# Pacing of the Pool engine's row gathers: an added wait on the per-slot landing semaphores inside `gather_pass`

A Trainium2 kernel in raw Bass, reviewed for correctness before it was run.

## The reference

~~~python
import numpy as np
import jax
import jax.numpy as jnp
def _softmax(x, axis=-1):
    return jax.nn.softmax(x, axis=axis)
def _gelu(x):
    return jax.nn.gelu(x, approximate=True)
def _silu(x):
    return jax.nn.silu(x)
def _sigmoid(x):
    return jax.nn.sigmoid(x)
def _layernorm(x, axis=-1, eps=1e-05):
    m = jnp.mean(x, axis=axis, keepdims=True)
    v = jnp.var(x, axis=axis, keepdims=True)
    return (x - m) / jnp.sqrt(v + eps)
def _scatter_add(tgt, idx, src, axis=0):
    return tgt.at[idx].add(src)
def _segment_sum(src, seg, n):
    return jax.ops.segment_sum(src, seg, n)
kernel_name = 'mk_gnn_preln_d4_gnn_r16_058497'
def setup_inputs(seed: int=0):
    np.random.seed(seed)
    _w = jnp.asarray
    def _rec_inputs():
        import jax
        import jax.numpy as jnp
        _gk = jax.random.key(seed)
        x = -0.000202 + 1 * jax.random.normal(jax.random.fold_in(_gk, 1), (6250, 128), jnp.float32)
        src = jax.random.randint(jax.random.fold_in(_gk, 2), (100000,), 0, 6250, jnp.int32)
        dst = jnp.minimum((6250 * jax.random.uniform(jax.random.fold_in(_gk, 3), (100000,)) ** 2.0).astype(jnp.int32), 99999)
        _o = jnp.argsort(dst, stable=True)
        src = src[_o]
        dst = dst[_o]
        edge_attr_16 = -1.02531e-05 + 0.999808 * jax.random.normal(jax.random.fold_in(_gk, 12), (100000, 16), jnp.float32)
        return (x, src, dst, edge_attr_16)
    x, src, dst, edge_attr_16 = _rec_inputs()
    def _L0_gnn_setup():
        import jax, jax.numpy as jnp
        import numpy as np
        N_NODES = 3125
        N_EDGES = 50000
        DIM = 128
        HEADS = 8
        DK = DIM // HEADS
        SQRT_DK = float(np.sqrt(DK))
        key = jax.random.key(seed)
        ks = jax.random.split(key, 12)
        inp = {'h': jax.random.normal(ks[0], (N_NODES, DIM), jnp.float32), 'src': jax.random.randint(ks[1], (N_EDGES,), 0, N_NODES, jnp.int32), 'dst': jax.random.randint(ks[2], (N_EDGES,), 0, N_NODES, jnp.int32), 'Wk': jax.random.normal(ks[3], (DIM, DIM), jnp.float32) / np.sqrt(DIM), 'bk': jnp.zeros((DIM,), jnp.float32), 'Wq': jax.random.normal(ks[4], (DIM, DIM), jnp.float32) / np.sqrt(DIM), 'bq': jnp.zeros((DIM,), jnp.float32), 'Wv': jax.random.normal(ks[5], (DIM, DIM), jnp.float32) / np.sqrt(DIM), 'bv': jnp.zeros((DIM,), jnp.float32), 'Wa': jax.random.normal(ks[6], (DIM, DIM), jnp.float32) / np.sqrt(DIM), 'ba': jnp.zeros((DIM,), jnp.float32), 'rel_att': jax.random.normal(ks[7], (HEADS, DK, DK), jnp.float32) / np.sqrt(DK), 'rel_msg': jax.random.normal(ks[8], (HEADS, DK, DK), jnp.float32) / np.sqrt(DK), 'rel_pri': jnp.ones((HEADS,), jnp.float32), 'skip': jnp.ones((1,), jnp.float32)}
        return inp
    _L0_gnn_all = _L0_gnn_setup()
    _L0_gnn_in = {k: v for k, v in _L0_gnn_all.items() if k in ('Wk', 'bk', 'Wq', 'bq', 'Wv', 'bv', 'Wa', 'ba', 'rel_att', 'rel_msg', 'rel_pri', 'skip')}
    del _L0_gnn_all
    def _L1_gnn_setup():
        import jax, jax.numpy as jnp
        import numpy as np
        N, E, C, EC, L = (3125, 37500, 128, 16, 4)
        LN_EPS = 1e-05
        key = jax.random.key(seed)
        ks = jax.random.split(key, 10)
        return {'x': jax.random.normal(ks[0], (N, C), jnp.float32), 'edge_attr': jax.random.normal(ks[1], (E, EC), jnp.float32), 'We': jax.random.normal(ks[2], (EC, C), jnp.float32) / np.sqrt(EC).astype(np.float32), 'be': jnp.zeros((C,), jnp.float32), 'W1': jax.random.normal(ks[3], (L, C, C), jnp.float32) / np.sqrt(C).astype(np.float32), 'b1': jnp.zeros((L, C), jnp.float32), 'W2': jax.random.normal(ks[4], (L, C, C), jnp.float32) / np.sqrt(C).astype(np.float32), 'b2': jnp.zeros((L, C), jnp.float32), 'gamma': jnp.ones((L, C), jnp.float32), 'beta': jnp.zeros((L, C), jnp.float32), 'edge_index': jax.random.randint(ks[5], (2, E), 0, N, dtype=jnp.int32)}
    _L1_gnn_all = _L1_gnn_setup()
    _L1_gnn_in = {k: v for k, v in _L1_gnn_all.items() if k in ('We', 'be', 'W1', 'b1', 'W2', 'b2', 'gamma', 'beta')}
    del _L1_gnn_all
    def _L2_gnn_setup():
        import jax, jax.numpy as jnp
        import numpy as np
        N_NODES = 6250
        N_FEAT = 128
        N_HID = 128
        N_EDGES = 100000
        def _gcn_conv(x, row, col, norm, W, b, n_nodes):
            h = x @ W
            msg = h[row] * norm[:, None]
            out = jax.ops.segment_sum(msg, col, num_segments=n_nodes)
            return out + b
        key = jax.random.key(seed)
        k1, k2, k3, k4 = jax.random.split(key, 4)
        x = jax.random.normal(k1, (N_NODES, N_FEAT), dtype=jnp.float32)
        edge_index = jax.random.randint(k2, (2, N_EDGES), 0, N_NODES, dtype=jnp.int64)
        W1 = jax.random.normal(k3, (N_FEAT, N_HID), dtype=jnp.float32) * (1.0 / np.sqrt(N_FEAT))
        b1 = jnp.zeros((N_HID,), dtype=jnp.float32)
        W2 = jax.random.normal(k4, (N_HID, N_HID), dtype=jnp.float32) * (1.0 / np.sqrt(N_HID))
        b2 = jnpis if False else jnp.zeros((N_HID,), dtype=jnp.float32)
        return {'x': x, 'edge_index': edge_index, 'W1': W1, 'b1': b1, 'W2': W2, 'b2': b2}
    _L2_gnn_all = _L2_gnn_setup()
    _L2_gnn_in = {k: v for k, v in _L2_gnn_all.items() if k in ('W1', 'b1', 'W2', 'b2')}
    del _L2_gnn_all
    def _L3_gnn_setup():
        import jax, jax.numpy as jnp
        import numpy as np
        N_NODES = 6250
        N_EDGES = 40000
        D_FEAT = 128
        key = jax.random.key(seed)
        k1, k2, k3, k4 = jax.random.split(key, 4)
        x = jax.random.normal(k1, (N_NODES, D_FEAT), dtype=jnp.float32)
        edge_index = jax.random.randint(k2, (2, N_EDGES), 0, N_NODES, dtype=jnp.int64)
        W = jax.random.normal(k3, (D_FEAT, D_FEAT), dtype=jnp.float32) / np.sqrt(D_FEAT)
        W_self = jax.random.normal(k4, (D_FEAT, D_FEAT), dtype=jnp.float32) / np.sqrt(D_FEAT)
        return {'x': x, 'edge_index': edge_index, 'W': W, 'W_self': W_self}
    _L3_gnn_all = _L3_gnn_setup()
    _L3_gnn_in = {k: v for k, v in _L3_gnn_all.items() if k in ('W', 'W_self')}
    del _L3_gnn_all
    return {'x': x, 'src': src, 'dst': dst, 'edge_attr_16': edge_attr_16, 'L0_gnn_Wk': _L0_gnn_in['Wk'], 'L0_gnn_bk': _L0_gnn_in['bk'], 'L0_gnn_Wq': _L0_gnn_in['Wq'], 'L0_gnn_bq': _L0_gnn_in['bq'], 'L0_gnn_Wv': _L0_gnn_in['Wv'], 'L0_gnn_bv': _L0_gnn_in['bv'], 'L0_gnn_Wa': _L0_gnn_in['Wa'], 'L0_gnn_ba': _L0_gnn_in['ba'], 'L0_gnn_rel_att': _L0_gnn_in['rel_att'], 'L0_gnn_rel_msg': _L0_gnn_in['rel_msg'], 'L0_gnn_rel_pri': _L0_gnn_in['rel_pri'], 'L0_gnn_skip': _L0_gnn_in['skip'], 'L1_gnn_We': _L1_gnn_in['We'], 'L1_gnn_be': _L1_gnn_in['be'], 'L1_gnn_W1': _L1_gnn_in['W1'], 'L1_gnn_b1': _L1_gnn_in['b1'], 'L1_gnn_W2': _L1_gnn_in['W2'], 'L1_gnn_b2': _L1_gnn_in['b2'], 'L1_gnn_gamma': _L1_gnn_in['gamma'], 'L1_gnn_beta': _L1_gnn_in['beta'], 'L2_gnn_W1': _L2_gnn_in['W1'], 'L2_gnn_b1': _L2_gnn_in['b1'], 'L2_gnn_W2': _L2_gnn_in['W2'], 'L2_gnn_b2': _L2_gnn_in['b2'], 'L3_gnn_W': _L3_gnn_in['W'], 'L3_gnn_W_self': _L3_gnn_in['W_self']}
def reference(x, src, dst, edge_attr_16, L0_gnn_Wk, L0_gnn_bk, L0_gnn_Wq, L0_gnn_bq, L0_gnn_Wv, L0_gnn_bv, L0_gnn_Wa, L0_gnn_ba, L0_gnn_rel_att, L0_gnn_rel_msg, L0_gnn_rel_pri, L0_gnn_skip, L1_gnn_We, L1_gnn_be, L1_gnn_W1, L1_gnn_b1, L1_gnn_W2, L1_gnn_b2, L1_gnn_gamma, L1_gnn_beta, L2_gnn_W1, L2_gnn_b1, L2_gnn_W2, L2_gnn_b2, L3_gnn_W, L3_gnn_W_self):
    import jax
    import jax.numpy as jnp
    def _L0_gnn_ref(h, src, dst, Wk, bk, Wq, bq, Wv, bv, Wa, ba, rel_att, rel_msg, rel_pri, skip):
        import jax, jax.numpy as jnp
        import numpy as np
        N_NODES = 3125
        N_EDGES = 50000
        DIM = 128
        HEADS = 8
        DK = DIM // HEADS
        SQRT_DK = float(np.sqrt(DK))
        N = h.shape[0]
        k = (h @ Wk + bk).reshape(N, HEADS, DK)
        q = (h @ Wq + bq).reshape(N, HEADS, DK)
        v = (h @ Wv + bv).reshape(N, HEADS, DK)
        k = jnp.einsum('nhi,hij->nhj', k, rel_att)
        v = jnp.einsum('nhi,hij->nhj', v, rel_msg)
        score = jnp.einsum('ehd,ehd->eh', q[dst], k[src]) * rel_pri / SQRT_DK
        smax = jax.ops.segment_max(score, dst, num_segments=N)
        e = jnp.exp(score - smax[dst])
        ssum = jax.ops.segment_sum(e, dst, num_segments=N)
        attn = e / ssum[dst]
        m = v[src] * attn[:, :, None]
        t = jax.ops.segment_sum(m, dst, num_segments=N).reshape(N, DIM)
        trans_out = t @ Wa + ba
        alpha = jax.nn.sigmoid(skip)
        new_h = trans_out * alpha + h * (1.0 - alpha)
        return new_h
    def _L1_gnn_ref(x, edge_attr, We, be, W1, b1, W2, b2, gamma, beta, edge_index):
        import jax, jax.numpy as jnp
        import numpy as np
        N, E, C, EC, L = (3125, 37500, 128, 16, 4)
        LN_EPS = 1e-05
        src = edge_index[0]
        dst = edge_index[1]
        ea = jax.nn.silu(edge_attr @ We + be)
        n = x.shape[0]
        for l in range(L):
            msg = jax.nn.relu(x[src] + ea)
            agg = jax.ops.segment_sum(msg, dst, num_segments=n)
            h = x + agg
            h = jax.nn.silu(h @ W1[l] + b1[l]) @ W2[l] + b2[l]
            y = x + h
            mu = y.mean(-1, keepdims=True)
            var = y.var(-1, keepdims=True)
            x = (y - mu) * jax.lax.rsqrt(var + LN_EPS) * gamma[l] + beta[l]
        return x
    def _L2_gnn_ref(x, edge_index, W1, b1, W2, b2):
        import jax, jax.numpy as jnp
        import numpy as np
        N_NODES = 6250
        N_FEAT = 128
        N_HID = 128
        N_EDGES = 100000
        def _gcn_conv(x, row, col, norm, W, b, n_nodes):
            h = x @ W
            msg = h[row] * norm[:, None]
            out = jax.ops.segment_sum(msg, col, num_segments=n_nodes)
            return out + b
        n = x.shape[0]
        loops = jnp.arange(n, dtype=edge_index.dtype)
        row = jnp.concatenate([edge_index[0], loops])
        col = jnp.concatenate([edge_index[1], loops])
        deg = jax.ops.segment_sum(jnp.ones_like(col, dtype=x.dtype), col, num_segments=n)
        dinv = jnp.where(deg > 0, jax.lax.rsqrt(deg), 0.0)
        norm = dinv[row] * dinv[col]
        h = jax.nn.relu(_gcn_conv(x, row, col, norm, W1, b1, n))
        out = jax.nn.relu(_gcn_conv(h, row, col, norm, W2, b2, n))
        return out
    def _L3_gnn_ref(x, edge_index, W, W_self):
        import jax, jax.numpy as jnp
        import numpy as np
        N_NODES = 6250
        N_EDGES = 40000
        D_FEAT = 128
        src = edge_index[0]
        tgt = edge_index[1]
        messages = jnp.take(x, src, axis=0) @ W
        aggr_out = jax.ops.segment_sum(messages, tgt, num_segments=x.shape[0])
        return aggr_out + x @ W_self
    edge_index = jnp.stack([src, dst])
    h = jnp.maximum(_layernorm(x, axis=-1), 0.0)
    x = x + _L0_gnn_ref(h, src, dst, L0_gnn_Wk, L0_gnn_bk, L0_gnn_Wq, L0_gnn_bq, L0_gnn_Wv, L0_gnn_bv, L0_gnn_Wa, L0_gnn_ba, L0_gnn_rel_att, L0_gnn_rel_msg, L0_gnn_rel_pri, L0_gnn_skip)
    h = jnp.maximum(_layernorm(x, axis=-1), 0.0)
    x = x + _L1_gnn_ref(h, edge_attr_16, L1_gnn_We, L1_gnn_be, L1_gnn_W1, L1_gnn_b1, L1_gnn_W2, L1_gnn_b2, L1_gnn_gamma, L1_gnn_beta, edge_index)
    h = jnp.maximum(_layernorm(x, axis=-1), 0.0)
    x = x + _L2_gnn_ref(h, edge_index, L2_gnn_W1, L2_gnn_b1, L2_gnn_W2, L2_gnn_b2)
    h = jnp.maximum(_layernorm(x, axis=-1), 0.0)
    x = x + _L3_gnn_ref(h, edge_index, L3_gnn_W, L3_gnn_W_self)
    return x
_drawn_inputs = setup_inputs
def setup_inputs(seed=0):
    import zlib
    import numpy as np
    out = dict(_drawn_inputs(seed))
    spreads = {'L0_gnn_bk': (0.0, 2.0),
     'L0_gnn_bq': (0.0, 0.8),
     'L0_gnn_bv': (0.0, 0.1),
     'L0_gnn_ba': (0.0, 0.1),
     'L0_gnn_rel_pri': (1.0, 0.6),
     'L1_gnn_be': (0.0, 0.414),
     'L1_gnn_b1': (0.0, 0.645),
     'L1_gnn_b2': (0.0, 0.538),
     'L1_gnn_gamma': (1.0, 0.2),
     'L1_gnn_beta': (0.0, 0.1),
     'L2_gnn_b1': (0.0, 0.1),
     'L2_gnn_b2': (0.0, 0.1)}
    factors = {'edge_attr_16': 2.849, 'L0_gnn_Wk': 4.489, 'L0_gnn_Wq': 5.658, 'L0_gnn_rel_att': 5.479}
    for name, (base, spread) in spreads.items():
        noise = np.random.default_rng([zlib.crc32(name.encode()), seed]).standard_normal(out[name].shape)
        drawn = base * np.exp(spread * noise) if base else spread * noise
        out[name] = jnp.asarray(drawn.astype(out[name].dtype))
    for name, factor in factors.items():
        out[name] = (out[name] * factor).astype(out[name].dtype)
    return out
~~~

## The kernel before

This version passed the check below.

Parts that the change does not touch are left out, as marked.

~~~python
from contextlib import ExitStack
import itertools
import numpy as np
import concourse.bass as bass
from concourse import mybir
def build_program(nc, t, out):
    f32, i32 = mybir.dt.float32, mybir.dt.int32
    ALU, ACT, AX = mybir.AluOpType, mybir.ActivationFunctionType, mybir.AxisListType
    ds = bass.ds
    P = 128
    N, D = t["x"].shape
    E, ED = t["edge_attr_16"].shape
    LAYERS = t["L1_gnn_W1"].shape[0]
    HEADS, DK = t["L0_gnn_rel_att"].shape[:2]
    J = 4
    CHUNK = J * P
    CHUNKS = -(-E // CHUNK)
    EP = CHUNKS * CHUNK
    WINDOWS = -(-N // P)
    NP = WINDOWS * P
    PAD_DST = NP - 1
    assert PAD_DST >= N
    STEPS = CHUNKS + WINDOWS - 1
    LAST = STEPS
    assert STEPS % 2 == 0 and CHUNKS % 4 == 0 and WINDOWS % 2 == 1
    RING = 7
    GROUP = 7
    assert CHUNKS % RING == 0 and WINDOWS % GROUP == 0
    FLAT = EP // P
    FH = J * HEADS
    AGGW = D + HEADS + 1
    COLS = D + HEADS + 1
    EPS = 1e-5
    FLOOR = -1.5e38
    CHUNK_, SLOT_, WIN_, GROUP_, END_ = (0, 255), (8, 7), (11, 63), (17, 7), (20, 1)
    UNROLL = 4
    BEFORE = 1
    ROWS = 2 * UNROLL
# ... lines 39 to 41 left out
    HALVES = ((0, 4), (4, 7))
    assert HALVES[-1][1] == GROUP
    N_ONEHOT = LAST + 2
    N_STEP = LAST + 1
    N_AGG = LAST
    ctx = ExitStack()
    with ctx:
        def sb(name, shape, dt=f32):
            return ctx.enter_context(nc.sbuf_tensor(name, shape, dt))
        def pb(name, shape, dt=f32):
            return ctx.enter_context(nc.psum_tensor(name, shape, dt))
        def sem(name):
            return ctx.enter_context(nc.semaphore(name))
        def dram(name, shape, dt=f32):
            return nc.dram_tensor(name, shape, dt).ap()
# ... lines 57 to 89 left out
        GROUP_WORDS = GROUP * D
# ... lines 91 to 239 left out
        idx_loaded = [sem("idx_loaded0"), sem("idx_loaded1")]
        rows_landed = [sem(f"rows_landed{r}") for r in range(RING)]
        gates_landed = [sem(f"gates_landed{r}") for r in range(RING)]
        values_landed = [sem(f"values_landed{r}") for r in range(RING)]
# ... lines 244 to 292 left out
        ea_copied = sem("ea_copied")
        waits_alone = {e: sem(f"waits_alone_{e}") for e in ("pe", "act", "dve", "pool", "sp")}
        out_stored = sem("out_stored")
        L1_PASS = 2
        CONV_PASS = L1_PASS + LAYERS
        LIN_PASS = CONV_PASS + 2
        GATE_TURNS = CHUNKS // UNROLL
        assert CHUNKS % UNROLL == 0 and UNROLL % 2 == 0 and GATE_TURNS < LAST // UNROLL
        sum_no = lambda k: k - 1
        N_ODD = LAST // 2 + 1
        onehot_no = lambda k, s: k * N_ONEHOT + s + (1 if isinstance(k, int) and k == 0 else N_ODD - N_ONEHOT + 1)
        GROUPS = WINDOWS // GROUP
# ... lines 305 to 380 left out
        ATTR_SPLIT = next(q for q in range(128, 0, -1) if E % q == 0 and q % 16 == 0) if E % 16 == 0 else 1
        full = (E // FLAT)
        rest = E - full * FLAT
        def loads_once():
            row = lambda a: a.partition_broadcast(P)
            col = lambda a: a.rearrange("(n a) -> n a", a=1)
            L = [
# ... lines 388 to 409 left out
        def _(sp):
# ... lines 411 to 454 left out
            sp.dma_start(steps_d.rearrange("(g p) -> p g", p=P), tabi[:, :]).then_inc(table_stored, 16)
            sp.wait_ge(table_stored, 16)
            sp.dma_start(steps[0:1, :], steps_d.rearrange("(a s) -> a s", a=1)).then_inc(steps_loaded, 16)
            sp.dma_start(tab_d[1].rearrange("(p w) d -> p (w d)", p=P),
                         score[:, :, :].rearrange("p c k -> p (c k)")[:, 0:WINDOWS * D]).then_inc(table_cleared, 16)
            def store_kv(w, u, turn):
                wait_alone(sp, "sp", qkv_kept, w + 1)
                sp.dma_start(kv_d[ds(w * P, P), :], kv_out[:, u, :]).then_inc(kv_stored[u], 16)
            each_window(sp, store_kv)
            sp.wait_ge(kv_stored[0], 16 * ((WINDOWS + 1) // 2))
            sp.wait_ge(kv_stored[1], 16 * (WINDOWS // 2))
            sp.wait_ge(steps_loaded, 16)
            dst_by_chunk = dst_d.rearrange("(c a i) -> c a i", a=1, i=CHUNK)
            by_chunk = lambda d: d.rearrange("(c p k) -> p c k", p=P, k=FH)
            flat = lambda d: d.rearrange("(p i) -> p i", p=P)
            def store_scores(turn):
                sp.dma_start(by_chunk(score_d)[:, ds(turn * RING, RING), :], score[:, ds(turn * RING, RING), :])\
                    .then_inc(scores_stored, 16)
            TURNS = CHUNKS // RING
            SPILL_LAG = 4
            assert LAST + 1 <= 255 and TURNS % 2 == 0 and TURNS >= 6 and 1 <= SPILL_LAG < RING
            idx_by_turn = src_d.rearrange("t (g c p j) -> t g p c j", c=RING, p=P, j=J)
            def load_free(first, count):
                regs = [sp.alloc_register(f"free_at{i}_{next(load_no)}") for i in range(count)]
                sp.load(regs, free_at[0:1, ds(first, count)])
                return [sp.snap(r, donate=True) & 255 for r in regs], regs
            def chunk_pass(k, kind, read_sem, read_base, table=0, also=None):
                gathers = kind != "values"
                before = 0 if kind == "scores" else (k - 1) * TURNS
                gates_before = (k - L1_PASS) * TURNS
                def load_idx(turn, half):
                    sp.dma_start(idx[:, half, :, :], idx_by_turn[ds(table, 1), ds(turn, 1)].rearrange("t g p c j -> p (t g c) j"))\
                        .then_inc(idx_loaded[half], 16)
                def fill(c, r):
                    if kind == "scores":
                        sp.dma_start(dst_rows[:, r, :], dst_by_chunk[ds(c, 1), 0, :].broadcast_to([P, CHUNK]))\
                            .then_inc(dst_row_landed[r], 16)
                    if kind == "edges":
                        sp.dma_start(gates[:, r, :, :], gate_d[ds(c, 1)].rearrange("c p (j d) -> p (c j) d", d=D))\
                            .then_inc(gates_landed[r], 16)
                    if kind == "values":
                        sp.dma_start(vals[:, r, :, 0:D], v_d[ds(c, 1)].rearrange("c p (j d) -> p (c j) d", d=D))\
                            .then_inc(values_landed[r], 16)
                def tell_dst_row(r, turn):
                    wait_alone(sp, "sp", dst_row_landed[r], (turn + 1) * 16)
                    sp.sem_inc(dst_row_ready, 1)
                def spill(c, r, turn):
                    wait_alone(sp, "sp", rows_landed[r], (turn + 1) * (16 * J))
                    sp.dma_start(v_d[ds(c, 1)].rearrange("c p (j d) -> p (c j) d", d=D),
                                 kv_rows[:, r, :, D:2 * D]).then_inc(spilled[r], 16)
                def follow(turn, r):
                    tell_dst_row((r - 1) % RING, turn if r >= 1 else turn - 1)
                    back = r >= SPILL_LAG
                    spill(turn * RING + (r - SPILL_LAG), (r - SPILL_LAG) % RING, turn if back else turn - 1)
                if gathers:
                    load_idx(0, 0)
                if kind in ("edges", "rows"):
                    wait_alone(sp, "sp", group_stored, (k - 1) * (16 * GROUPS))
                    wait_alone(sp, "sp", segsum_ready, N_STEP * sum_no(k))
                wait_alone(sp, "sp", read_sem, read_base)
                if gathers:
                    load_idx(1, 1)
                for r in range(RING):
                    if gathers:
                        sp.sem_inc(slot_free, 1)
                    fill(r, r)
                    if kind == "scores" and r >= 1:
                        tell_dst_row(r - 1, 0)
                    if kind == "scores" and r >= SPILL_LAG:
                        spill(r - SPILL_LAG, r - SPILL_LAG, 0)
                if also is not None:
                    also()
                def make_turn(turn, half, more=True):
                    early = 0 if isinstance(turn, int) and turn == 1 else 1
                    freed, regs = load_free(turn * RING - (RING + early), RING + early)
                    for r in range(RING):
                        if kind == "scores":
                            wait_alone(sp, "sp", read_sem, freed[early + r])
                            sp.wait_ge(spilled[r], turn * 16).then_inc(slot_free, 1)
                        elif gathers:
                            sp.wait_ge(read_sem, freed[early + r] + read_base).then_inc(slot_free, 1)
                        else:
                            wait_alone(sp, "sp", read_sem, freed[early + r] + read_base)
                        fill(turn * RING + r, r)
                        if kind == "scores":
                            follow(turn, r)
                            if r == 1 and early:
                                wait_alone(sp, "sp", score_added, freed[0])
                                store_scores(turn - 2)
                    if gathers and more:
                        load_idx(turn + 1, 1 - half)
                    for reg in regs:
                        sp.free_register(reg)
                make_turn(1, 1)
                with engine_loop(sp, 0, TURNS // 2 - 2) as i:
                    make_turn(i * 2 + 2, 0)
                    make_turn(i * 2 + 3, 1)
                make_turn(TURNS - 2, 0)
                make_turn(TURNS - 1, 1, more=False)
                if kind == "scores":
                    tell_dst_row(RING - 1, TURNS - 1)
                    for r in range(RING - SPILL_LAG, RING):
                        spill((TURNS - 1) * RING + r, r, TURNS - 1)
            sp.wait_ge(table_cleared, 16)
            chunk_pass(0, "scores", products_made, 0)
            for r in range(RING):
                sp.wait_ge(spilled[r], 16 * (CHUNKS // RING))
            sp.wait_ge(score_added, N_STEP)
            store_scores(TURNS - 2)
            store_scores(TURNS - 1)
            sp.wait_ge(scores_stored, 16 * (CHUNKS // RING))
            score_flat = score[:, :, :].rearrange("p c k -> p (c k)")
            sp.dma_start(score_flat, flat(score_d)).then_inc(scores_flat, 16)
            sp.wait_ge(exp_ready, HEADS)
            sp.dma_start(flat(weight_d), scan_a).then_inc(weights_stored, 16)
            sp.wait_ge(weights_stored, 16)
            sp.dma_start(score[:, 0:RING, :], by_chunk(weight_d)[:, 0:RING, :]).then_inc(first_weights_loaded, 16)
            def load_weights():
                sp.dma_start(score[:, RING:CHUNKS, :], by_chunk(weight_d)[:, RING:CHUNKS, :]).then_inc(weights_loaded, 16)
            chunk_pass(1, "values", segsum_ready, 0, also=load_weights)
            def layer_loads(l):
                one = lambda a: a[ds(l, 1)]
                sp.dma_start(w1[:, :], one(t["L1_gnn_W1"]).rearrange("l a b -> (l a) b")).then_inc(layer_weights, 16)
                sp.dma_start(w2[:, :], one(t["L1_gnn_W2"]).rearrange("l a b -> (l a) b")).then_inc(layer_weights, 16)
                sp.dma_start(b1_col[:, :], one(t["L1_gnn_b1"]).rearrange("l a -> a l")).then_inc(layer_weights, 16)
                for n, name in enumerate(("L1_gnn_b2", "L1_gnn_gamma", "L1_gnn_beta")):
                    sp.dma_start(b2_row[:, n, :], one(t[name]).broadcast_to([P, D])).then_inc(layer_weights, 16)
            with sp.Fori(0, LAYERS) as l:
                k = l + L1_PASS
                chunk_pass(k, "edges", gates_added, l * N_STEP, l & 1, also=lambda: layer_loads(l))
            sp.wait_ge(gates_added, LAYERS * N_STEP)
            for n in range(3):
                k = CONV_PASS + n
                chunk_pass(k, "rows", segsum_ready, N_STEP * sum_no(k), (LAYERS + n) % 2)
            sp.wait_ge(out_stored, 16 * (GROUPS + 1))
        @block.gpsimd
        def _(pool):
            nc.gpsimd.memset(int_flat[:, :], PAD_DST)
            nc.gpsimd.memset(zeros[:, :], 0.0)
            nc.gpsimd.memset(src_flat[:, :, :], 0).then_inc(consts_made, 1)
            nc.gpsimd.memset(x_res[:, N // P:WINDOWS, :], 0.0).then_inc(cleared, 1)
            nc.gpsimd.memset(edge_nb[:, :], -1.0)
            nc.gpsimd.iota(iota_f[:, :], [[1, P]], base=0, channel_multiplier=0,
                           allow_small_or_imprecise_dtypes=True)
            nc.gpsimd.iota(node_id[:, :], [[P, WINDOWS + 1]], base=0, channel_multiplier=1,
                           allow_small_or_imprecise_dtypes=True)
            nc.gpsimd.iota(win_base[:, :], [[P, WINDOWS + 1]], base=0, channel_multiplier=0,
                           allow_small_or_imprecise_dtypes=True)
            nc.gpsimd.iota(iota_chunk[:, :], [[1, CHUNKS]], base=0, channel_multiplier=0,
                           allow_small_or_imprecise_dtypes=True)
            nc.gpsimd.iota(step_id[:, :], [[P, 2]], base=0, channel_multiplier=1,
                           allow_small_or_imprecise_dtypes=True)
            nc.gpsimd.memset(ones_row[:, :], 1.0)
            nc.gpsimd.memset(rel[:, :, :], 0.0)
            nc.gpsimd.memset(w_edge[:, :, :], 0.0)
            nc.gpsimd.memset(attr_t[:, :, :], 1.0)
            nc.gpsimd.memset(zero_col[:, :], 0.0)
            nc.gpsimd.memset(q_res[:, WINDOWS, :], 0.0)
            nc.gpsimd.memset(score[:, :, :], 0.0)
            nc.gpsimd.memset(ident[:, :], 0.0).then_inc(consts_made, 1)
            pool.wait_ge(consts_made, 2)
            nc.gpsimd.affine_select(out=ident[:, :], in_=ident[:, :], compare_op=ALU.not_equal, fill=1.0,
                                    base=0, pattern=[[-1, P]], channel_multiplier=1).then_inc(consts_made, 1)
            with if_unsorted(pool, "pool"):
                pool.sem_inc(batches_moved, 1)
                with pool.Fori(0, FLAT) as i:
                    wait_alone(pool, "pool", sort_ready, i + 1)
                    wait_alone(pool, "pool", sort_attr_loaded, (i + 1) * 16)
                    place = lambda n: bass.IndirectOffsetOnAxis(ap=sort_idx[:, n:n + 1], axis=0)
                    sources = src_d.rearrange("t (e a) -> (t e) a", a=1)
                    for n in range(2):
                        pool.indirect_dma_start(sources, place(n), sort_src[:, n:n + 1], None).then_inc(sources_moved, 16)
                    pool.indirect_dma_start(dst_d.rearrange("(e a) -> e a", a=1), place(0), sort_dst, None)\
                        .then_inc(edges_moved, 16)
                    pool.indirect_dma_start(attr_sorted_d, place(0), sort_attr, None).then_inc(edges_moved, 16)
                    wait_alone(pool, "pool", sources_moved, (i + 1) * 32)
                    wait_alone(pool, "pool", edges_moved, (i + 1) * 32)
                    pool.sem_inc(batches_moved, 1)
            def gather_pass(k, table, gated=False):
                first = isinstance(k, int) and k == 0
                target = kv_rows if first else ring
                before = 0 if first else (k - 1) * (CHUNKS // RING)
                pairs_before = 0 if first else (k - 1) * (CHUNKS // (2 * RING))
                gates_before = (k - L1_PASS) * (CHUNKS // RING)
                def tell_rows(r, turn):
                    if gated:
                        wait_alone(pool, "pool", gates_landed[r], (gates_before + turn + 1) * 16)
                    pool.wait_ge(rows_landed[r], (before + turn + 1) * (16 * J)).then_inc(rows_ready, 1)
                def body(c, n, pair):
                    half, r = divmod(n, RING)
                    turn = pair * 2 + half
                    if r == 0:
                        pool.wait_ge(idx_loaded[half], (pairs_before + pair + 1) * 16)
                    wait_alone(pool, "pool", slot_free, before * RING + c + 1)
                    for j in range(J):
                        pool.indirect_dma_start(
                            target[:, r, j, :], None, table,
                            bass.IndirectOffsetOnAxis(ap=idx[:, half, r, j:j + 1], axis=0)).then_inc(rows_landed[r], 16)
                        if j == J - 2 and not is_first(c):
                            tell_rows((r - 1) % RING, turn if r >= 1 else turn - 1)
                each_chunk(pool, 2 * RING, body)
                tell_rows(RING - 1, CHUNKS // RING - 1)
            def keep_h(w, u, turn):
                pool.wait_ge(h0_ready, w + 1)
                nc.gpsimd.tensor_copy(h_res[:, ds(w, 1), :], node_u[:, u:u + 1, :]).then_inc(h0_kept, 1)
            each_window(pool, keep_h)
            gather_pass(0, kv_d)
            pool.wait_ge(first_weights_loaded, 16)
            nc.gpsimd.memset(vals[:, :, :, D + HEADS:COLS], 1.0).then_inc(ones_set, 1)
            def weigh(c, r, turn):
                wait_alone(pool, "pool", values_landed[r], (turn + 1) * 16)
                nc.gpsimd.tensor_copy(vals[:, r, :, D:D + HEADS],
                                      score[:, ds(c, 1), :].rearrange("p c (j h) -> p (c j) h", h=HEADS))
                nc.gpsimd.tensor_tensor(
                    out=vals[:, r, :, 0:D].rearrange("p j (h d) -> p j h d", d=DK),
                    in0=vals[:, r, :, 0:D].rearrange("p j (h d) -> p j h d", d=DK),
                    in1=score[:, ds(c, 1), :].rearrange("p c (j h a) -> p (c j) h a", h=HEADS, a=1)
                        .to_broadcast([P, J, HEADS, DK]),
                    op=ALU.mult).then_inc(weighted, 1)
                if isinstance(c, int) and c == RING - 1:
                    pool.wait_ge(weights_loaded, 16)
            each_chunk(pool, RING, weigh)
            pool.wait_ge(weighted, CHUNKS)
            tables = tab_d.rearrange("t n d -> (t n) d")
            with pool.Fori(0, LAYERS) as l:
                gather_pass(l + L1_PASS, tables, gated=True)
            for n in range(3):
                gather_pass(CONV_PASS + n, tables)
        @block.tensor
        def _(pe):
            pe.sem_inc(node_turned, 1)
            pe.wait_ge(consts_made, 3)
            pe.wait_ge(order_counted, 1)
            nc.tensor.matmul(ps_mm[1][:, 0:1], ones_row[:, :], sort_small[:, 0:1], start=True, stop=True)\
                .then_inc(order_summed, 1)
            with if_unsorted(pe, "pe"):
                pe.wait_ge(sort_tri_made, 1)
                with pe.Fori(0, NP) as i:
                    wait_alone(pe, "pe", sort_counted, i + 1)
                    nc.tensor.matmul(ps_mm[1][:, 0:1], sort_tri, sort_run[:, FLAT - 1:FLAT], start=True, stop=True)
                    nc.tensor.matmul(ps_mm[1][:, 1:2], ones_row[:, :], sort_run[:, FLAT - 1:FLAT], start=True, stop=True)\
                        .then_inc(sort_summed, 1)
            pe.wait_ge(lasts_made, 1)
            nc.tensor.matmul(ps_mm[0][:, 0:CHUNKS], ones_row[0:1, :], last_step[0:1, :],
                             start=True, stop=True).then_inc(lasts_spread, 1)
            pe.wait_ge(params_loaded, 16 * len(loads_once()))
            nc.tensor.transpose(ps_t[0][:, 0:P], w_in[:, 0, :], ident[:, :])
            nc.tensor.transpose(ps_t[0][:, P:2 * P], w_in[:, 1, :], ident[:, :]).then_inc(w_turned, 1)
            pe.wait_ge(w_copied, 1)
            for n in range(2):
                nc.tensor.matmul(ps_big[0][:, n * D:n * D + D], w_in_t[:, n, :], rel[:, n, :], start=True, stop=True)
                last = nc.tensor.matmul(ps_big[1][:, n * D:n * D + D], b_mat[:, n, :], rel[:, n, :], start=True, stop=True)
            last.then_inc(w_fused, 1)
            pe.wait_ge(w_ready, 1)
            def project(w, u):
                pe.wait_ge(h0t_ready, w + 1)
                if not (isinstance(w, int) and w < 2):
                    pe.wait_ge(qkv_kept, w - 1)
                nc.tensor.matmul(ps_big[u][:, 0:3 * D], node_t[:, u, :], w_qkv[:, :, :].rearrange("p a d -> p (a d)"),
                                 start=True, stop=True).then_inc(qkv_ready, 1)
            def turn_h0(w, u, turn):
                pe.wait_ge(h0_ready, w + 1)
                if not (isinstance(w, int) and w < 2):
                    pe.wait_ge(h0t_ready, w - 1)
                nc.tensor.transpose(ps_t[u][:, 0:P], node_u[:, u, :], ident[:, :]).then_inc(h0_turned, 1)
                if not is_first(w):
                    project(w - 1, 1 - u)
            each_window(pe, turn_h0)
            project(WINDOWS - 1, 0)
            pe.wait_ge(steps_loaded, 16)
            def spread_q(s, u, turn, row):
                pe.wait_ge(onehot_ready, s + 1)
                if is_first(s):
                    pe.wait_ge(qkv_kept, WINDOWS)
                else:
                    pe.wait_ge(products_made, s - 1)
                for j in range(J):
                    last = nc.tensor.matmul(ps_big[u][:, j * D:j * D + D], onehot_t[:, u, j, :],
                                            q_res[:, ds(row.get(WIN_, WINDOWS), 1), :].rearrange("p w d -> p (w d)"),
                                            start=True, stop=True)
                last.then_inc(q_spread, 1)
            def spread_with_gates(s, u, turn, row):
                spread_q(s, u, turn, row)
                if not is_first(s):
                    wait_alone(pe, "pe", ea_copied, s)
                    pe.wait_ge(gate_ready, s - 1)
                    nc.tensor.matmul(ps_mm[1 - u][:, :], attr_t[0:J * ED + 1, 1 - u, :],
                                     w_edge[0:J * ED + 1, :, :].rearrange("p j d -> p (j d)"),
                                     start=True, stop=True).then_inc(edge_projected, 1)
                if isinstance(s, int) and s == CHUNKS:
                    return
                wait_alone(pe, "pe", ea_loaded[u], (turn + 1) * 16)
                nc.tensor.transpose(ps_t[u][0:J * ED, 0:P], ea_in[:, u, :], ident[:, :]).then_inc(ea_turned, 1)
            each_step(pe, "pe", spread_with_gates, turns=(0, GATE_TURNS - 1))
            each_step(pe, "pe", spread_with_gates, turns=(GATE_TURNS - 1, GATE_TURNS))
            each_step(pe, "pe", spread_q, turns=(GATE_TURNS, LAST // UNROLL))
            pe.wait_ge(gate_ready, CHUNKS + 1)
            pe.wait_ge(ends_ready, 1)
            for n in range(4):
                last = nc.tensor.transpose(ps_mm[0][0:HEADS, n * P:(n + 1) * P], ends[:, n, :], ident[:, :])
            last.then_inc(ends_turned, 1)
            pe.wait_ge(carry_row, 1)
            for n in range(2):
                last = nc.tensor.transpose(ps_mm[1][:, n * HEADS:(n + 1) * HEADS], chain_c[:, n, :], ident[0:HEADS, 0:HEADS])
            last.then_inc(ends_turned, 1)
            def sum_segments(k, s, u, row, width, rhs, ready, ready_at):
                n = sum_no(k)
                if not (isinstance(k, int) and k == 1):
                    pe.wait_ge(onehot_ready, onehot_no(k, s))
                for sem_, at in zip(ready, ready_at):
                    pe.wait_ge(sem_, at)
                banks = seg_banks(k)
                if isinstance(s, int) and s < len(banks):
                    pe.wait_ge(agg_added, n * N_AGG)
                elif len(banks) > 2:
                    pe.wait_ge(agg_added, s - 3)
                else:
                    pe.wait_ge(agg_added, n * N_AGG + s - 1)
                for j in range(J):
                    last = nc.tensor.matmul(banks[u % len(banks)][:, 0:width], onehots[:, u, j, :], rhs(j), start=j == 0, stop=j == J - 1)
                last.then_inc(segsum_ready, 1)
            def turn_group(n, g, halves):
                wait_alone(pe, "pe", node_in_ready, n * GROUPS + g + 1)
                wait_alone(pe, "pe", node_t_ready, (n * GROUPS + g) * 2 + (g * (len(halves) - 2) + 1))
                for (a, b), source, bank in halves:
                    for i in range(a, b):
                        last = nc.tensor.transpose(bank[:, (i - a) * P:(i - a + 1) * P], source[:, i, :], ident[:, :])
                    last.then_inc(node_turned, 1)
            def sum_products(n, g, halves, products, ready):
                wait_alone(pe, "pe", node_finished, n * GROUPS + g + 1)
                for h, (a, b) in enumerate(HALVES):
                    ready(h)
                    for i in range(a, b):
                        pairs = products(i)
                        for m, (left, right) in enumerate(pairs):
                            last = nc.tensor.matmul(sums_of(n)[h][:, (i - a) * D:(i - a + 1) * D], left, right,
                                                    start=m == 0, stop=m == len(pairs) - 1)
                    last.then_inc(node_mm2_ready, 1)
            of_window = lambda t_, i: t_[:, i * P:(i + 1) * P]
            halves_u = [(h, group_u, ps_t[n]) for n, h in enumerate(HALVES)]
            halves_self = [(h, self_u, ps_big[n]) for n, h in enumerate(HALVES)]
            def attend_turn(g):
                turn_group(0, g, halves_u)
            def attend_sum(g):
                sum_products(0, g, halves_u, lambda i: [(of_window(group_t, i), w_out[:, :])],
                             lambda h: wait_alone(pe, "pe", node_t_ready, g * 2 + (h + 2)))
            def attend(s, u, turn, row):
                slot = row.get(SLOT_, RING - 1)
                if u % 2 == 0:
                    pe.wait_ge(even_ready, turn + 1)
                else:
                    pe.wait_ge(onehot_ready, N_ONEHOT + turn + 1)
                sum_segments(1, s, u, row, COLS, lambda j: vals[:, ds(slot, 1), j, :].rearrange("p s k -> p (s k)"),
                             (weighted,), (row.get(CHUNK_, CHUNKS - 1) + 1,))
            pe.wait_ge(ones_set, 1)
            for turns in ((0, 1), (1, LAST // UNROLL)):
                each_step(pe, "pe", attend, buffers=4, behind={1: attend_turn, 2: attend_sum}, turns=turns)
            attend_turn(GROUPS - 1)
            attend_sum(GROUPS - 1)
            with pe.Fori(0, LAYERS) as l:
                k = l + L1_PASS
                n = l + 1
                def layer_turn(g):
                    turn_group(n, g, halves_u)
                def layer_hidden(g):
                    wait_alone(pe, "pe", layer_weights, (l + 1) * 96)
                    for h, (a, b) in enumerate(HALVES):
                        wait_alone(pe, "pe", node_t_ready, (n * GROUPS + g) * 2 + (h + 2))
                        nc.tensor.matmul(ps_t[h][:, 0:(b - a) * P], w1[:, :], group_t[:, a * P:b * P],
                                         start=True, stop=True).then_inc(node_mm1_ready, 1)
                def layer_sum(g):
                    sum_products(n, g, halves_u, lambda i: [(of_window(group_h, i), w2[:, :])],
                                 lambda h: wait_alone(pe, "pe", node_h_ready, (l * GROUPS + g) * 2 + (h + 1)))
                def add_gates(s, c, slot, u):
                    wait_alone(pe, "pe", rows_ready, c + sum_no(k) * CHUNKS + 1)
                    wait_alone(pe, "pe", msg_ready, s + l * N_STEP - (0 if is_first(s) else 1))
                    for n, source in enumerate((gates, ring)):
                        last = nc.tensor.matmul(ps_big[u][:, :], ident[:, :],
                                                source[:, ds(slot, 1), :, :].rearrange("p s j d -> p (s j d)"),
                                                start=n == 0, stop=n == 1)
                    last.then_inc(gates_added, 1)
                add_gates(0, 0, 0, 0)
                def edge_layer(s, u, turn, row):
                    if not (isinstance(s, int) and s == LAST):
                        add_gates(s + 1, row.get(CHUNK_, CHUNKS - 1, 1), row.get(SLOT_, RING - 1, 1), 1 - u)
                    sum_segments(k, s, u, row, D, lambda j: msg[:, u, j, 0:D], (msg_ready,), (l * N_STEP + s + 1,))
                for turns in ((0, LAST // UNROLL - 1), (LAST // UNROLL - 1, LAST // UNROLL)):
                    each_step(pe, "pe", edge_layer, behind={1: layer_turn, 2: layer_hidden, 3: layer_sum}, turns=turns)
                for part in (layer_turn, layer_hidden, layer_sum):
                    part(GROUPS - 1)
            for i_conv in range(3):
                k = CONV_PASS + i_conv
                n_conv = sum_no(k)
                def conv_turn(g):
                    turn_group(n_conv, g, halves_u if i_conv < 2 else halves_u + halves_self)
                def conv_sum(g):
                    if i_conv < 2:
                        sum_products(n_conv, g, halves_u, lambda i: [(of_window(group_t, i), w_conv[:, i_conv, :])],
                                     lambda h: wait_alone(pe, "pe", node_t_ready, g * 2 + (n_conv * GROUPS * 2 + h + 2)))
                    else:
                        sum_products(n_conv, g, halves_u, lambda i: [(of_window(group_t, i), w_conv[:, 2, :]),
# ... lines 856 to 1026 left out
        def _(dve):
            V = nc.vector
# ... lines 1029 to 1031 left out
            OPS_ROOT = 13
# ... lines 1033 to 1199 left out
            EARLY = 3
# ... lines 1201 to 1303 left out
            OPS_STATISTICS = 2 + OPS_ROOT
            OPS_NORM = OPS_STATISTICS + 1
            OPS_ATT = 1 + OPS_STATISTICS
# ... lines 1307 to 1360 left out
            OPS_LAYER, OPS_RESIDUAL = OPS_STATISTICS + 4, 1 + OPS_NORM + 1
# ... lines 1362 to 1401 left out
            OPS_CONV = (2, 3 + OPS_NORM, 0)
# ... lines 1403 to 1442 left out
_INS = ['x', 'src', 'dst', 'edge_attr_16', 'L0_gnn_Wk', 'L0_gnn_bk', 'L0_gnn_Wq', 'L0_gnn_bq', 'L0_gnn_Wv', 'L0_gnn_bv',
# ... lines 1444 to 1446 left out
def kernel(**inputs):
# ... lines 1448 to 1453 left out
    for name in _INS:
        a = _np.ascontiguousarray(inputs[name])
        arrays[f"in_{name}"] = a
        aps[name] = nc.dram_tensor(f"in_{name}", a.shape, _mybir.dt.from_np(a.dtype), kind="ExternalInput").ap()
    out = nc.dram_tensor("out_x", inputs["x"].shape, _mybir.dt.float32, kind="ExternalOutput").ap()
# ... lines 1459 to 1461 left out
~~~

## The change

The Pool queue issues `J` = 4 indirect gathers per chunk into one ring slot, each adding 16 to `rows_landed[r]`. The change makes Pool pause at the end of each chunk until three of that chunk's four gathers are accounted for, so that at most one gather is outstanding when the next chunk begins. The slot is still announced through `tell_rows`, which waits for all four gathers and overlaps the last one with the next chunk's issue. The threshold is built from the same pass and turn counters as the existing full-count wait.

~~~diff
--- before.py
+++ after.py
@@ -651,8 +651,9 @@
                             target[:, r, j, :], None, table,
                             bass.IndirectOffsetOnAxis(ap=idx[:, half, r, j:j + 1], axis=0)).then_inc(rows_landed[r], 16)
                         if j == J - 2 and not is_first(c):
                             tell_rows((r - 1) % RING, turn if r >= 1 else turn - 1)
+                    wait_alone(pool, "pool", rows_landed[r], (before + turn) * (16 * J) + 16 * (J - 1))
                 each_chunk(pool, 2 * RING, body)
                 tell_rows(RING - 1, CHUNKS // RING - 1)
             def keep_h(w, u, turn):
                 pool.wait_ge(h0_ready, w + 1)
~~~

## The check

The check is the build for the chip, then a run in the instruction-level simulator with its race detector on. The run must end, and the outputs must be finite and agree with the reference within bounds. The ways it can end:

A. it passes
B. a data race: two accesses to the same memory (SBUF, PSUM or DRAM) that nothing orders, a PSUM bank conflict among them
C. a semaphore race: a wait that different increments can meet, or an increment or clear that is not ordered with a wait and can change what the wait sees
D. deadlock or hang: instructions wait on each other for ever, whether the build finds the cycle, the simulator stops, or the run times out
E. NaN or inf turns up in an output or on the way
F. wrong values: finite, but they differ from the reference by more than the check allows
G. a read of memory that was never written or still holds another tile's data, or an access out of bounds
H. the build refuses the kernel: no space, an operand or instruction that the hardware rules do not allow, or a check of the builder such as low-precision accumulation
I. the chip stops the program with an error

## The review, before the run

**Sizes.** E = 100000 and `CHUNK` = 512 give `CHUNKS` = 196, so with `RING` = 7 there are 28 turns per pass. Each turn adds 4 × 16 = 64 to each `rows_landed[r]`.

**Base of the new threshold.** It is `(before + turn) * (16 * J) + 16 * (J - 1)`, that is 64·(before + turn) + 48. For pass 0, slot 0, the values are 48, 112, 176 and so on. The full counts in `tell_rows` are 64, 128, 192. `before` is 0 in pass 0 and `(k - 1) * 28` later. Pass 1 ("values") does no gathers, so pass 2 starts at 28 and the base is exact.

**Deadlock.** The wait follows all four `indirect_dma_start` calls of the chunk. Nothing that Pool issues later is needed for them to land. `idx_loaded[half]` and `slot_free` were passed earlier in the trip. The delayed `rows_ready` of slot r only waits for work already issued. No cycle is visible.

**Data in the ring.** Consumers go by `rows_ready`, incremented only after `pool.wait_ge(rows_landed[r], (before + turn + 1) * (16 * J))`. The spill in pass 0 waits for `(turn + 1) * (16 * J)`. Both are full counts and unchanged. Reuse of a slot still goes through `slot_free`. No access relies on the new wait, so no data race or stale read appears.

**Reuse of the semaphore.** Before Pool refills slot r it has waited for the previous turn's 64 in `tell_rows`, one chunk later or at the end of the pass. So at the new wait exactly four increments are open, and all earlier ones are ordered before it.

**Index tile.** `idx[:, half, r, j:j + 1]` is reloaded as before. Pool only becomes slower.

**Builder.** The expression has the same form as other `wait_alone` arguments (product plus constant). Shapes, dtypes and PSUM are untouched. The largest value is about 64 × 28 × 8 = 14336.

**Least trusted place: the 48 itself.** Four DMAs are in flight on one semaphore, each adding 16, and the wait asks for 48 of the 64. Any three of the four can meet it: {0,1,2}, {0,1,3}, {0,2,3} or {1,2,3}. Nothing orders their completions. All four are issued back to back from Pool, with at most a `tell_rows` for another slot between the third and the fourth.

Being on one queue does not help. The Trainium skill's DMA page ("DMA: Bandwidth & Descriptors") says that completion is not in order per issuing engine, and that an intermediate value does not tell which bytes have landed. On the chip, single engine increments of all four can also mix to reach 48.

The surrounding kernel avoids this everywhere visible. `idx_loaded`, `gates_landed`, `values_landed` and `spilled` have one semaphore per slot with one DMA in flight. Where several DMAs share one (`layer_weights` 96, `sources_moved` 32, `rows_landed` 64), the wait asks for the whole sum, so every increment is needed. `first_weights_loaded` and `weights_loaded` are kept apart although both come from SP. The new line is the first wait in the shown code for a partial sum of unordered increments.

A detector that checks which increments satisfy a wait should report it at the first chunk of pass 0: `rows_landed[0]` >= 48 with four open +16s. The only escape is a detector that treats one Pool queue's completions as ordered, or that ignores an ambiguous wait which guards no access. In that case the values would be right and the run would pass.

**Numerics.** Unchanged.

Chances: A 17%, B 2%, C 76%, D 2%, E 0.5%, F 0.5%, G 0.5%, H 1%, I 0.5%.

Forecast: C

## The result

The version failed with a semaphore race.

~~~text
SemaphoreRace: Pool (I-2312) waits for semaphore $154 rows_landed0 >= 48, which can be met by Pool (I-2302) (incremented it to 16), Pool (I-2305) (incremented it to 32), Pool (I-2308) (incremented it to 48) and also by Pool (I-2305) (incremented it to 32), Pool (I-2308) (incremented it to 48), Pool (I-2311) (incremented it to 64): on hardware the wait may pass after either.
~~~

## The repair

A later version passed the same check. Against the failing version:

~~~diff
--- before.py
+++ after.py
@@ -644,23 +644,26 @@
                     half, r = divmod(n, RING)
                     turn = pair * 2 + half
                     if r == 0:
                         pool.wait_ge(idx_loaded[half], (pairs_before + pair + 1) * 16)
                     wait_alone(pool, "pool", slot_free, before * RING + c + 1)
                     for j in range(J):
                         pool.indirect_dma_start(
                             target[:, r, j, :], None, table,
                             bass.IndirectOffsetOnAxis(ap=idx[:, half, r, j:j + 1], axis=0)).then_inc(rows_landed[r], 16)
-                        if j == J - 2 and not is_first(c):
+                        if first:
+                            if j == 0 and not (isinstance(c, int) and c < 2):
+                                tell_rows((r - 2) % RING, turn if r >= 2 else turn - 1)
+                        elif j == J - 2 and not is_first(c):
                             tell_rows((r - 1) % RING, turn if r >= 1 else turn - 1)
-                    wait_alone(pool, "pool", rows_landed[r], (before + turn) * (16 * J) + 16 * (J - 1))
                 each_chunk(pool, 2 * RING, body)
-                tell_rows(RING - 1, CHUNKS // RING - 1)
+                for r in range(RING - 2 if first else RING - 1, RING):
+                    tell_rows(r, CHUNKS // RING - 1)
             def keep_h(w, u, turn):
                 pool.wait_ge(h0_ready, w + 1)
                 nc.gpsimd.tensor_copy(h_res[:, ds(w, 1), :], node_u[:, u:u + 1, :]).then_inc(h0_kept, 1)
             each_window(pool, keep_h)
             gather_pass(0, kv_d)
             pool.wait_ge(first_weights_loaded, 16)
             nc.gpsimd.memset(vals[:, :, :, D + HEADS:COLS], 1.0).then_inc(ones_set, 1)
             def weigh(c, r, turn):
                 wait_alone(pool, "pool", values_landed[r], (turn + 1) * 16)
~~~

## Why

**The line.** The fault is the one added line, `wait_alone(pool, "pool", rows_landed[r], (before + turn) * (16 * J) + 16 * (J - 1))`. It asks for a partial sum of increments that nothing orders among themselves.

**The arithmetic.** `J` is 4, and each gather of a chunk ends in `.then_inc(rows_landed[r], 16)`. One chunk therefore adds 64 to the semaphore of its slot.

The new threshold is 64·(before + turn) + 48. The message names slot 0 and 48, so before + turn is 0. Gather passes after the first have `before` of at least 28, which leaves pass 0, turn 0, `r` = 0: the first chunk Pool gathers.

For that chunk `is_first(c)` suppresses `tell_rows`. The four gathers are I-2302, I-2305, I-2308 and I-2311, and the wait is I-2312 directly behind them.

**The order of events.** Pool issues all four gathers without waiting for any of them. When it reaches I-2312, four increments of 16 are open and three suffice.

In the simulated run they arrived in issue order, to 16, 32, 48 and 64. Nothing makes that order certain. The tool prints two of the possible sets: the first three gathers, and the last three without I-2302. After the wait it is therefore unknown which gather has landed, which is what the message objects to.

**Later trips.** The same holds on every later trip by reading. `tell_rows` has collected the previous turn's full 64 before slot `r` is refilled, so again exactly four increments are open and three are asked for. The run stopped at the first, so the later ones are not run.

**Why the older waits on this semaphore are sound.** `pool.wait_ge(rows_landed[r], (before + turn + 1) * (16 * J))` and the spill's `(turn + 1) * (16 * J)` ask for all 64. Every increment is needed, so only one set meets them.

**The repair.** Deleting the `wait_alone` line removes the fault, and it is a cure. The ambiguous wait is gone, and every remaining wait shown on `rows_landed` is for a full count. No consumer loses protection, because none was ordered by that line.

The deletion alone is enough. The failing version without that line is exactly the kernel before, which passed the same check.

The other lines of the repair change pacing:

- In pass 0, `tell_rows` now runs at `j == 0` and two chunks behind, with `(r - 2) % RING`.
- The tail loop `for r in range(RING - 2 if first else RING - 1, RING)` announces what is then still owed: two slots in pass 0, one slot in the later gather passes.

These lines have nothing to do with the race. They let more gathers be in flight before Pool waits, where the removed line allowed fewer.

**Not settled.** The body of `wait_alone` is left out, so its part in the emitted instruction is not visible. The evidence gives no timing for either pacing. Whether the detector would have gone on to report anything else in the failing version is unknown, since it stopped here.

## On a chip

No wrong data would be expected: the ring reader that is shown, `add_gates`, goes by `rows_ready`, and the spill by its own wait, and both stand behind the full 64; the readers in the parts left out ran without the added line in the version that passed. The ambiguity is real on hardware, though, because the Trainium skill's "DMA: Bandwidth & Descriptors" says the up to 16 engines of a DMA finish independently and an intermediate value does not tell which bytes have landed, so 48 can be made up of parts of all four gathers and the wait does not ensure that "at most one gather is outstanding". This rests on that page and the code; nothing was run on a chip.

## The review in hindsight

The forecast was right, and the deciding step was "Four DMAs are in flight on one semaphore, each adding 16, and the wait asks for 48 of the 64. Any three of the four can meet it". Its list of sets includes the two that the tool printed, and it placed the report at `rows_landed[0]` >= 48 in the first chunk of pass 0, where it came.

Two further steps carried weight. The review showed that the previous turn's 64 is already collected, so exactly four increments are open at the wait. It also traced `rows_ready` and the spill to full counts, which ruled out a data race in favour of a semaphore race.

The escapes it allowed, a detector that trusts the order of one queue or skips a wait that guards no access, did not apply: the tool reported a wait that guards nothing, on increments all from Pool. No real flaw is found.

## What to carry to other kernels

When a change adds a wait on a DMA semaphore, count the increments that can be open at that point. If the threshold asks for more than has surely arrived already, but for less than that plus their sum, different sets may meet it, even when every DMA was issued by one engine in order. To learn that some of several transfers have landed, give each in-flight transfer its own semaphore, or wait for the full sum, and check that no later transfer that is unordered with those increments can add to the same semaphore before the wait has passed. A wait meant only for pacing is judged by the same rule, even if no read or write depends on it.
